# A change to a kernel

A Trainium2 kernel in Tile. Each change is traced through the code before it is run; then its result is given, and at the end why.

## The inputs

The reference program's inputs, by name, type and shape:

~~~text
L0_attn_x: float32 [8, 512, 128]
L0_attn_W_in: float32 [4, 128, 776]
L0_attn_conv_w: float32 [4, 512, 4]
L0_attn_conv_b: float32 [4, 512]
L0_attn_dt_bias: float32 [4, 8]
L0_attn_A_log: float32 [4, 8]
L0_attn_D: float32 [4, 8]
L0_attn_gate_norm_w: float32 [4, 256]
L0_attn_W_out: float32 [4, 256, 128]
L0_attn_block_norm_w: float32 [4, 128]
L0_attn_final_norm_w: float32 [128]
L0_ffn_norm_weight: float32 [128]
L0_ffn_router_w: float32 [8, 128]
L0_ffn_sw1: float32 [128, 512]
L0_ffn_sb1: float32 [512]
L0_ffn_sw2: float32 [512, 128]
L0_ffn_sb2: float32 [128]
L0_ffn_ew1: float32 [8, 128, 512]
L0_ffn_eb1: float32 [8, 512]
L0_ffn_ew2: float32 [8, 512, 128]
L0_ffn_eb2: float32 [8, 128]
L0_c: float32 [8, 128]
L0_wmod: float32 [128, 768]
~~~

## The kernel

This version passes the check below. Parts that the changes do not touch are left out, as marked.

~~~python
from contextlib import ExitStack
import concourse.bass as bass
import concourse.tile as tile
from concourse import mybir
from concourse._compat import with_exitstack
from concourse.masks import make_identity
F32 = mybir.dt.float32
AF = mybir.ActivationFunctionType
ALU = mybir.AluOpType
AX = mybir.AxisListType
PSUM = bass.MemoryType.PSUM
P = 128
# ... lines 13 to 18 stand in the diff
    ctx: ExitStack,
    tc: tile.TileContext,
    x: bass.AP,
    W_in: bass.AP,
    conv_w: bass.AP,
    conv_b: bass.AP,
    dt_bias: bass.AP,
    A_log: bass.AP,
    D: bass.AP,
    gate_w: bass.AP,
    W_out: bass.AP,
    block_w: bass.AP,
    final_w: bass.AP,
    ffn_w: bass.AP,
    router_w: bass.AP,
    sw1: bass.AP,
    sb1: bass.AP,
    sw2: bass.AP,
    sb2: bass.AP,
    ew1: bass.AP,
    eb1: bass.AP,
    ew2: bass.AP,
    eb2: bass.AP,
    c: bass.AP,
    wmod: bass.AP,
    out: bass.AP,
):
    nc = tc.nc
    B, L, DM = x.shape
    NL, _, NPROJ = W_in.shape
    DI = W_out.shape[1]
    NH = D.shape[1]
    E, _, FH = ew1.shape
    NC = L // Q
    NB = DI // P
    NX = NB + 2
    KT = conv_w.shape[2]
    HB = P // HD
# ... lines 57 to 62 stand in the diff
    norm = ctx.enter_context(tc.tile_pool(name="norm", bufs=2))
    cT = const.tile([P, B], F32, name="cT")
    wm = const.tile([P, 6 * DM], F32, name="wm")
    bw = const.tile([P, NL], F32, name="bw")
    gw = const.tile([P, NL, NB], F32, name="gw")
    cw = const.tile([P, NL, NX, KT], F32, name="cw")
    cbias = const.tile([P, NL, NX], F32, name="cbias")
    dtb = const.tile([P, NL, NH], F32, name="dtb")
    negA = const.tile([P, NL, NH], F32, name="negA")
    Dch = const.tile([P, NL, NB], F32, name="Dch")
    fw = const.tile([P, DM], F32, name="fw")
    nw = const.tile([P, 1], F32, name="nw")
    hs = {}
    with nc.allow_non_contiguous_dma(reason="small parameters, laid out once"):
        nc.scalar.dma_start(cT, c.rearrange("b d -> d b"))
        nc.scalar.dma_start(wm, wmod)
        nc.gpsimd.dma_start(bw, block_w.rearrange("l p -> p l"))
        nc.gpsimd.dma_start(cw, conv_w.rearrange("l (k p) t -> p l k t", p=P))
        nc.gpsimd.dma_start(cbias, conv_b.rearrange("l (k p) -> p l k", p=P))
    ident = const.tile([P, P], F32, name="ident")
    make_identity(nc, ident)
    ones = const.tile([P, P], F32, name="ones")
    nc.gpsimd.memset(ones, 1.0)
    upto = const.tile([P, P], F32, name="upto")
# ... lines 87 to 92 stand in the diff
    nc.scalar.activation(sc, cT, AF.Silu)
    scb = const.tile([P, B, P], F32, name="scb")
    nc.vector.tensor_copy(scb, sc.unsqueeze(2).to_broadcast([P, B, P]))
    with nc.allow_non_contiguous_dma(reason="small parameters, laid out once"):
        nc.gpsimd.dma_start(
            dtb.rearrange("p l h -> p (l h)"),
# ... lines 99 to 110 left out
        nc.gpsimd.dma_start(fw, final_w.partition_broadcast(P))
        nc.gpsimd.dma_start(nw, ffn_w.unsqueeze(1))
    def step(gen):
        return gen is not None and next(gen, gen) is not gen
    def finish(gen):
        while step(gen):
            pass
# ... lines 118 to 123 stand in the diff
        rs = small.tile([P, NC], F32, tag="rs", name=f"rs{name}")
        for s in range(NC):
            nc.vector.bn_stats(st[:, s, :], xt[:, s, :])
        for s in range(NC):
            nc.vector.bn_aggr(mv[:, s, :], st[:, s, :])
        yield
        rsqrt(rs, mv[:, :, 1], 1.0, 1e-5)
        yield
        for s in range(NC):
            nc.vector.tensor_scalar(
                ht[:, s, :], xt[:, s, :], mv[:, s, 0:1], rs[:, s : s + 1], ALU.subtract, ALU.mult
            )
        nc.vector.tensor_mul(ht, ht, scale.unsqueeze(1).to_broadcast([P, NC, DM]))
        nc.vector.tensor_add(ht, ht, shift.unsqueeze(1).to_broadcast([P, NC, DM]))
        yield
# ... lines 139 to 147 stand in the diff
        yield
        hn = norm.tile([P, NC, DM], F32, tag="hn", name=f"hn{name}")
        for s in range(NC):
            nc.scalar.activation(hn[:, s, :], ht[:, s, :], AF.Copy, scale=rs[:, s : s + 1])
        for _ in range(rest):
            yield
        pt = bank(f"pt{name}")
        for s in range(NC):
            nc.tensor.transpose(pt[:, s * P : (s + 1) * P], hn[:, s, :], ident)
        hT = pool.tile([P, L], F32, tag="hT", name=f"hT{name}")
# ... lines 158 to 181 stand in the diff
        Wi, Wo, dg = {}, {}, {}
        hT, sz, xbc, px, pz = {}, {}, {}, {}, {}
        vs, us, rr, ww, dts, aa, pcs, cums, edec, dtd, crow, ecum = ({} for _ in range(12))
        dV, Ms, xTs, xds, xes, pg, py, st, gs, sqs, po = ({} for _ in range(11))
        def load_weights(l):
            Wi[l] = wp.tile([P, NPROJ], F32, tag="Wi", name=f"Wi{l}")
            nc.sync.dma_start(Wi[l], W_in[l])
            Wo[l] = wp.tile([P, NB, DM], F32, tag="Wo", name=f"Wo{l}")
            nc.sync.dma_start(Wo[l], W_out[l].rearrange("(k p) m -> p k m", p=P))
        def scale_weights(l):
            dg[l] = wp.tile([P, NB, P], F32, tag="dg", name=f"dg{l}")
            for k in range(NB):
# ... lines 194 to 205 stand in the diff
            hs[b] = ht
            yield from layernorm_mod(xt, md[:, 1, :], md[:, 0, :], ht, f"A{b}")
            yield from rms_transposed(b, 1e-5, bw[:, 0:1], f"A{b}", pbank, htp)
            hT[b] = hTs.pop(b)
        def renorm(u):
            l, b = divmod(u, B)
            yield from rms_transposed(b, 1e-5, bw[:, l + 1 : l + 2], f"_{u}", pbank, htp, NC - 2)
            hT[u + B] = hTs.pop(b)
        def project_x(v, k):
            l = v // B
            px[v, k] = pbank(f"px{v}_{k}")
            c0 = DI + k * P
            nc.tensor.matmul(px[v, k][:, :L], Wi[l][:, c0 : c0 + P], hT[v], start=True, stop=True)
        def project_z(v):
            l = v // B
            for k in range(NB):
                pz[v, k] = pbank(f"pz{v}_{k}")
                nc.tensor.matmul(pz[v, k][:, :L], Wi[l][:, k * P : (k + 1) * P], hT[v], start=True, stop=True)
        def conv_first(v, k):
# ... lines 225 to 227 left out
            nc.scalar.activation(
# ... lines 229 to 231 left out
                bias=cbias[:, l, k : k + 1],
                scale=cw[:, l, k, KT - 1 : KT],
# ... lines 234 to 244 left out
        def silu(v):
            sz[v] = szp.tile([P, NB, L], F32, tag="sz", name=f"sz{v}")
            for k in range(NB):
                nc.scalar.activation(sz[v][:, k, :], pz.pop((v, k))[:, :L], AF.Silu)
            nc.scalar.activation(xbc[v], xbc[v], AF.Silu)
        def project_dt(v):
            l = v // B
            g, bi = divmod(v, GROUP)
            pp = pbank(f"pdt{v}")
            for s in range(NC):
                nc.tensor.matmul(
                    pp[:, s * NH : (s + 1) * NH], hT[v][:, s * P : (s + 1) * P], Wi[l][:, DT0:], start=True, stop=True
                )
            if bi == 0:
                vs[g] = grp.tile([P, GROUP, n], F32, tag="v", name=f"v{g}")
            nc.vector.tensor_add(
                vs[g][:, bi, :].rearrange("p (s h) -> p s h", h=NH),
                pp[:, :n].rearrange("p (s h) -> p s h", h=NH),
# ... lines 263 to 269 stand in the diff
            m = GROUP * n
# ... lines 271 to 278 stand in the diff
            nc.vector.tensor_mul(r, q[:, 1, :], rec)
            nc.vector.tensor_mul(q[:, 2, :], q[:, 1, :], rec)
            nc.vector.scalar_tensor_tensor(w, q[:, 2, :], 0.25, r, ALU.mult, ALU.mult)
        def softplus_c(g):
            m = GROUP * n
            w = ww[g]
            u = pbank(f"spc{g}")[:, :m]
            nc.vector.tensor_scalar(u, w, 1.0 / 15, 1.0 / 13, ALU.mult, ALU.add)
            nc.vector.tensor_mul(u, u, w)
            for k in range(5, 2, -1):
                to = us[g] if k == 3 else u
                nc.vector.scalar_tensor_tensor(to, u, 1.0 / (2 * k + 1), w, ALU.add, ALU.mult)
        def softplus_d(g):
            l = g * GROUP // B
            m = GROUP * n
            r, w, v = rr.pop(g), ww.pop(g), vs.pop(g).rearrange("p g n -> p (g n)")
            u = pbank(f"spd{g}")[:, :m]
# ... lines 296 to 315 left out
        def sums_b(g):
            m = GROUP * n
            pc = pcs.pop(g)
            cums[g] = grp.tile([P, m], F32, tag="cum", name=f"cum{g}")
# ... lines 320 to 335 left out
        def decay_rows(i):
            u, s, g, h0 = where(i)
            dV[i] = df.tile([P, NH, Q], F32, tag="dV", name=f"dV{i}")
# ... lines 339 to 353 left out
        def decay_mask(i):
            nc.gpsimd.affine_select(
                out=dV[i],
                in_=dV[i],
                pattern=[[0, NH], [1, Q]],
                compare_op=ALU.is_ge,
                fill=-200.0,
                base=0,
                channel_multiplier=-1,
# ... lines 363 to 368 left out
        def transposes(i):
# ... lines 370 to 372 left out
            pt = psX.tile([P, 512], F32, tag="x", name=f"ptx{i}")
            for k in range(w // P):
                nc.tensor.transpose(pt[:, k * P : (k + 1) * P], xbc[u][:, k, t], ident)
            xTs[i] = w3.tile([P, DI + P], F32, tag="xT", name=f"xT{i}")
            nc.scalar.copy(xTs[i][:, :w], pt[:, :w])
        def weigh(i):
            u, s, g, h0 = where(i)
            xv = xTs[i][:, :DI].rearrange("p (h d) -> p h d", d=HD)
            xds[i] = w3.tile([P, NH, HD], F32, tag="xd", name=f"xd{i}")
            nc.gpsimd.tensor_mul(xds[i], xv, dts[g][:, h0 : h0 + NH].unsqueeze(2).to_broadcast([P, NH, HD]))
            if s < NC - 1:
                xes[i] = wk.tile([P, NH, HD], F32, tag="xe", name=f"xe{i}")
                nc.gpsimd.tensor_mul(
                    xes[i], xv, dtd[g][:, h0 : h0 + NH].unsqueeze(2).to_broadcast([P, NH, HD])
                )
        def gram(i):
            u, s, g, h0 = where(i)
            t = item_slice(i)
# ... lines 391 to 398 stand in the diff
            py[i] = psY.tile([P, 2 * NB, Q], F32, tag="y", name=f"py{i}")
            if s:
                for k in range(NB):
                    nc.tensor.matmul(
                        py[i][:, k, :],
                        st[i - 1][:, k * P : (k + 1) * P],
                        xbc[u][:, NB + 1, t],
# ... lines 406 to 409 left out
            if s < NC - 1:
                nc.tensor.matmul(
                    py[i][:, NB:, :],
                    xTs[i][:, DI:],
                    xes.pop(i).rearrange("p h d -> p (h d)"),
                    start=(s == 0),
                    stop=True,
                    skip_group_check=True,
                )
            xTs.pop(i)
        def state_decay(i):
# ... lines 421 to 427 stand in the diff
                    st[i - 1].rearrange("p (h d) -> p h d", d=HD),
                    edec[g][:, 1, h0 : h0 + NH].unsqueeze(2).to_broadcast([P, NH, HD]),
                )
        def state_next(i):
            u, s, g, h0 = where(i)
            if s:
                nc.vector.tensor_mul(py[i][:, :NB, :], py[i][:, :NB, :], ecum[u][:, :, s - 1, :])
            if s == NC - 1:
                return
            new = py[i][:, NB:, :].rearrange("p k q -> p (k q)")
            if s == 0:
                nc.scalar.copy(st[i], new)
            else:
                nc.vector.tensor_add(st[i], st[i], new)
        def chunk_out(i):
            u, s, g, h0 = where(i)
            l = u // B
            t = item_slice(i)
            xd, M = xds.pop(i), Ms.pop(i)
            for k in range(NB):
# ... lines 448 to 455 left out
                for j in range(HB):
                    h = k * HB + j
                    nc.tensor.matmul(
                        py[i][j * HD : (j + 1) * HD, k, :],
                        xd[:, h, :],
                        M[:, h, :],
                        start=False,
                        stop=True,
                        skip_group_check=True,
# ... lines 465 to 471 stand in the diff
            nc.scalar.activation(sqs[i], gs[i], AF.Square)
        def project_out(i):
            l = i // NC // B
            g, sq = gs.pop(i), sqs.pop(i)
            pp = psO.tile([P, 512], F32, tag="o", name=f"po{i}")
            for k in range(NB):
                nc.tensor.matmul(pp[:, DM : DM + 1], sq[:, k, :], ones[:, 0:1], start=(k == 0), stop=(k == NB - 1))
            for k in range(NB):
                nc.tensor.matmul(pp[:, :DM], g[:, k, :], Wo[l][:, k, :], start=(k == 0), stop=(k == NB - 1))
            po[i] = pp
        def out_scale(i):
            rs = small.tile([P, 1], F32, tag="rg", name=f"rg{i}")
            nc.vector.tensor_scalar(rs, po[i][:, DM : DM + 1], 1.0 / DI, 1e-5, ALU.mult, ALU.add)
            nc.gpsimd.tensor_tensor(rs, rs, mhalf[:, 0:1], ALU.pow)
            po[i] = po[i], rs
        def out_add(i):
            pp, rs = po.pop(i)
            b, s = i // NC % B, i % NC
            nc.vector.scalar_tensor_tensor(hs[b][:, s, :], pp[:, :DM], rs, hs[b][:, s, :], ALU.mult, ALU.add)
        def item(i):
            return 0 <= i < NI
        def unit(v):
            return 0 <= v < U
        def group_stages(p, stages):
            for stage, late in stages:
                q, r = divmod(p - late, NC)
                if r == 0 and unit(q) and q % GROUP == GROUP - 1:
                    stage(q // GROUP)
        actx.enter_context(tc.manual_schedule())
# ... lines 501 to 506 stand in the diff
            if (p + 2 * NC) % (NC * B) == 0 and unit(p // NC + 2):
                load_weights((p // NC + 2) // B)
            if p % (NC * B) == NC and unit(v):
                scale_weights(v // B)
            if p == NC:
                nc.scalar.activation(negA, negA, AF.Exp)
                nc.scalar.mul(negA, negA, -1.0)
            if (p + EARLY) % NC == 0 and 0 <= (p + EARLY) // NC < B:
                gens[(p + EARLY) // NC] = enter((p + EARLY) // NC)
            if t % NC == 3 and unit(t // NC - 1) and t // NC - 1 + B < U:
                gens[t // NC - 1 + B] = renorm(t // NC - 1)
# ... lines 518 to 553 left out
            if unit(vc):
                conv_tap(vc, jc, 2)
                conv_tap(vc, jc, 3)
                px.pop((vc, jc))
            for key in list(gens):
                if not step(gens[key]):
                    del gens[key]
            if j == 1 and unit(v):
                project_dt(v)
            group_stages(p, ((softplus_a, 2), (softplus_b, 3), (softplus_c, 5), (softplus_d, 6), (sums_b, 7)))
            if unit(v):
                project_x(v, j)
                conv_first(v, j)
            if j == 0 and unit(v - 1):
# ... lines 568 to 726 stand in the diff
    "L0_attn_conv_w",
    "L0_attn_conv_b",
    "L0_attn_dt_bias",
    "L0_attn_A_log",
    "L0_attn_D",
# ... lines 732 to 748 left out
def kernel(**inputs):
# ... lines 750 to 756 left out
    for name in _INS:
        a = _np.ascontiguousarray(inputs[name])
        arrays[f"in_{name}_dram"] = a
        args.append(
            nc.dram_tensor(f"in_{name}_dram", a.shape, _mybir.dt.from_np(a.dtype), kind="ExternalInput").ap()
        )
    shape = inputs["L0_attn_x"].shape
    args.append(nc.dram_tensor("out_0_dram", shape, _mybir.dt.float32, kind="ExternalOutput").ap())
# ... lines 765 to 768 left out
~~~

## The check

Each version is built for the chip and then run in the instruction-level simulator with its race detector on. The run must end, and the outputs must be finite and agree with the reference within bounds. A version can fail by a data race, a semaphore race, a deadlock, NaN or inf, wrong values, a read of memory that it has not written, or a refusal by the build. The simulator fills memory that was never written with NaN and refuses most reads of bytes that still belong to an earlier tile. Tile gives a tile its slot at its first write; tiles of one tag take their slots in the order in which the code first writes them, while other ready work may be reordered; a deadlock over slots is found when the kernel is built. The race detector takes semaphore waits and drains, with what follows from them, as order. Queue order serves between TensorE's matmuls and transposes, except in the row-tile case below; on another engine it does not order a compute instruction's write after an earlier compute instruction's read, whatever the distance. It also counts as data races, when nothing orders them, two engines on one PSUM bank and 32-partition quadrant, reads included; two matmuls from different row tiles of one tiling mode into one bank and quadrant; and two Pool instructions in which different Q7 cores both read or both write the same 16 partitions, the cores being counted from each operand's start partition. A wait on an engine's compute instruction covers its earlier compute instructions. Most reads of SBUF or PSUM bytes last written under another tensor's name are refused, padding included.

## Change 1, to the kernel above

~~~diff
--- before.py
+++ after.py
@@ -13,6 +13,7 @@
 Q = 128
 HD = 32
 GROUP = 2
+TT = 256
 LEAD = 4
 @with_exitstack
 def adaln_mamba_moe(
@@ -57,6 +58,10 @@
     FK = FH // P
     DT0 = NPROJ - NH
     E1 = E + 1
+    T = B * L
+    ER = T
+    NT = (2 * T + E * (TT - 1)) // TT
+    RW = DM + 2
     const = ctx.enter_context(tc.tile_pool(name="const", bufs=1))
     stay = ctx.enter_context(tc.tile_pool(name="stay", bufs=B))
     small = ctx.enter_context(tc.tile_pool(name="small", bufs=4))
@@ -87,6 +92,7 @@
     nc.gpsimd.affine_select(
         out=upto, in_=ones, pattern=[[1, P]], compare_op=ALU.is_ge, fill=0.0, base=0, channel_multiplier=-1
     )
+    unread = const.tile([P, DM], F32, name="unread")
     mhalf = const.tile([P, NC], F32, name="mhalf")
     nc.gpsimd.memset(mhalf, -0.5)
     sc = const.tile([P, B], F32, name="sc")
@@ -118,6 +124,9 @@
     def rsqrt(dst, src, scale, eps):
         nc.gpsimd.tensor_scalar(dst, src, scale, eps, ALU.mult, ALU.add)
         nc.gpsimd.tensor_tensor(dst, dst, mhalf[:, : dst.shape[1]], ALU.pow)
+    def squares(ht, ss):
+        for s in range(NC):
+            nc.scalar.activation(unread, ht[:, s, :], AF.Square, accum_out=ss[:, s : s + 1])
     def layernorm_mod(xt, scale, shift, ht, name):
         st = small.tile([P, NC, 6], F32, tag="st", name=f"st{name}")
         mv = small.tile([P, NC, 2], F32, tag="mv", name=f"mv{name}")
@@ -139,9 +148,7 @@
     def rms_transposed(b, eps, wcol, name, bank, pool, rest=1):
         ht = hs[b]
         ss = small.tile([P, NC], F32, tag="ss", name=f"ss{name}")
-        sq = norm.tile([P, NC, DM], F32, tag="hn", name=f"sqh{name}")
-        for s in range(NC):
-            nc.scalar.activation(sq[:, s, :], ht[:, s, :], AF.Square, accum_out=ss[:, s : s + 1])
+        squares(ht, ss)
         yield
         rs = small.tile([P, NC], F32, tag="rs", name=f"rr{name}")
         rsqrt(rs, ss, 1.0 / DM, eps)
@@ -158,24 +165,190 @@
         nc.scalar.activation(hT, pt[:, :L], AF.Copy, scale=wcol)
         hTs[b] = hT
     hTs = {}
+    fp = ctx.enter_context(tc.tile_pool(name="fp", bufs=1))
+    fx = ctx.enter_context(tc.tile_pool(name="fx", bufs=B))
+    frow = ctx.enter_context(tc.tile_pool(name="frow", bufs=3))
+    f1 = ctx.enter_context(tc.tile_pool(name="f1", bufs=1))
+    f2 = ctx.enter_context(tc.tile_pool(name="f2", bufs=2))
+    lists = ctx.enter_context(tc.tile_pool(name="lists", bufs=1, space=bass.MemoryType.DRAM))
+    rwT = fp.tile([P, E], F32, name="rwT")
+    b1 = fp.tile([P, E1, FK], F32, name="b1")
+    b2 = fp.tile([E1, DM], F32, name="b2")
+    w1s = fp.tile([P, FH], F32, name="w1s")
+    w2s = fp.tile([P, FK, DM], F32, name="w2s")
+    rank = fp.tile([P, E], F32, name="rank")
+    below = fp.tile([P, P], F32, name="below")
+    base = fp.tile([P, NC, E], F32, name="base")
+    tok = fp.tile([P, NC], F32, name="tok")
+    blank = fp.tile([P, 2, RW], F32, name="blank")
+    taken = [fp.tile([P, E], F32, name="cum0")]
+    xg = lists.tile([E * ER + TT, RW], F32, name="xg")
+    yg = lists.tile([2 * T + TT, DM], F32, name="yg")
+    def prepare_experts():
+        with nc.allow_non_contiguous_dma(reason="small parameters, laid out once"):
+            nc.sync.dma_start(rwT, router_w.rearrange("e d -> d e"))
+            nc.sync.dma_start(b1[:, :E, :], eb1.rearrange("e (k p) -> p e k", p=P))
+            nc.sync.dma_start(b1[:, E, :], sb1.rearrange("(k p) -> p k", p=P))
+        nc.sync.dma_start(b2[:E, :], eb2)
+        nc.sync.dma_start(b2[E:, :], sb2.unsqueeze(0))
+        nc.sync.dma_start(w1s, sw1)
+        nc.sync.dma_start(w2s, sw2.rearrange("(k p) o -> p k o", p=P))
+        for e in range(E):
+            nc.gpsimd.memset(rank[:, e : e + 1], float(E - e))
+            nc.gpsimd.memset(base[:, :, e], float(e * ER))
+        nc.gpsimd.memset(taken[0], 0.0)
+        nc.gpsimd.memset(blank, 0.0)
+        exact = dict(allow_small_or_imprecise_dtypes=True)
+        yield
+        nc.gpsimd.tensor_sub(below, upto, ident)
+        nc.gpsimd.iota(tok, pattern=[[1, NC]], base=0, channel_multiplier=NC, **exact)
+        nc.gpsimd.iota(blank[:, :, DM + 1], pattern=[[1, 2]], base=2 * T, channel_multiplier=2, **exact)
+        for e in range(E + 1):
+            yield
+            n = ER if e < E else TT
+            nc.sync.dma_start(
+                xg[e * ER : e * ER + n, :].rearrange("(n p s) w -> p n (s w)", p=P, s=2),
+                blank.rearrange("p s w -> p (s w)").unsqueeze(1).to_broadcast([P, n // TT, 2 * RW]),
+            )
+        yield
+    gbs, xs, shared_in, scatters, late = {}, {}, {}, [], {}
+    def rejoin(b):
+        pm = pbank(f"pmF{b}")
+        nc.tensor.matmul(pm[:, : 4 * DM], scb[:, b, :], wm[:, 2 * DM :], start=True, stop=True)
+        pv = pm[:, : 4 * DM].rearrange("p (k d) -> p k d", d=DM)
+        gates = pv[:, 0:4:3, :]
+        yield
+        h = hs[b]
+        md = norm.tile([P, 2, DM], F32, tag="md", name=f"mdF{b}")
+        mag = f1.tile([P, 2, DM], F32, tag="mag", name=f"mag{b}")
+        sgn = f1.tile([P, 2, DM], F32, tag="sgn", name=f"sgn{b}")
+        nc.scalar.activation(mag, gates, AF.Abs)
+        nc.scalar.copy(md[:, 0, :], pv[:, 1, :])
+        nc.scalar.activation(md[:, 1, :], pv[:, 2, :], AF.Copy, bias=1.0)
+        ss = small.tile([P, NC], F32, tag="ss", name=f"ssF{b}")
+        squares(h, ss)
+        yield
+        nc.vector.tensor_scalar(sgn, gates, 0.0, 2.0, ALU.is_ge, ALU.mult)
+        nc.vector.tensor_scalar_max(mag, mag, 0.25)
+        gb = fx.tile([P, DM], F32, tag="gb", name=f"gb{b}")
+        gbs[b] = gb
+        ga = f1.tile([P, DM], F32, tag="ga", name=f"ga{b}")
+        nc.vector.scalar_tensor_tensor(ga, sgn[:, 0, :], -1.0, mag[:, 0, :], ALU.add, ALU.mult)
+        nc.vector.scalar_tensor_tensor(gb, sgn[:, 1, :], -1.0, mag[:, 1, :], ALU.add, ALU.mult)
+        nc.vector.tensor_mul(ga, ga, fw)
+        rs = small.tile([P, NC], F32, tag="rs", name=f"rrF{b}")
+        rsqrt(rs, ss, 1.0 / DM, 1e-5)
+        yield
+        for s in range(NC):
+            nc.vector.scalar_tensor_tensor(h[:, s, :], h[:, s, :], rs[:, s : s + 1], ga, ALU.mult, ALU.mult)
+        nc.vector.tensor_add(xs[b], xs[b], h)
+        yield from layernorm_mod(xs[b], md[:, 1, :], md[:, 0, :], h, f"F{b}")
+        ss = small.tile([P, NC], F32, tag="ss", name=f"ssG{b}")
+        squares(h, ss)
+        yield
+        rs = small.tile([P, NC], F32, tag="rs", name=f"rrG{b}")
+        rsqrt(rs, ss, 1.0 / DM, 1e-8)
+        yield
+        rows = [frow.tile([P, NC, RW], F32, tag=f"row{c}", name=f"row{c}_{b}") for c in range(2)]
+        for s in range(NC):
+            nc.scalar.activation(rows[0][:, s, :DM], h[:, s, :], AF.Copy, scale=rs[:, s : s + 1])
+        yield
+        pt = pbank(f"ptF{b}")
+        for s in range(NC):
+            nc.tensor.transpose(pt[:, s * P : (s + 1) * P], rows[0][:, s, :DM], ident)
+        nc.vector.tensor_copy(rows[1][:, :, :DM], rows[0][:, :, :DM])
+        yield
+        hT = h.rearrange("p s d -> p (s d)")
+        nc.scalar.activation(hT, pt[:, :L], AF.Copy, scale=nw)
+        yield
+        pr = pbank(f"pr{b}")
+        for s in range(NC):
+            nc.tensor.matmul(pr[:, s * E : (s + 1) * E], hT[:, s * P : (s + 1) * P], rwT, start=True, stop=True)
+        yield
+        def t3(tag):
+            return f2.tile([P, NC, E], F32, tag=tag, name=f"{tag}{b}")
+        def t2(tag):
+            return f2.tile([P, NC], F32, tag=tag, name=f"{tag}{b}")
+        def wide(col):
+            return col.unsqueeze(2).to_broadcast([P, NC, E])
+        p = t3("prob")
+        nc.scalar.activation(p.rearrange("p s e -> p (s e)"), pr[:, : NC * E], AF.Exp, scale=-1.0)
+        yield
+        rk = rank.unsqueeze(1).to_broadcast([P, NC, E])
+        nc.vector.tensor_scalar_add(p, p, 1.0)
+        nc.vector.reciprocal(p, p)
+        def first_largest(src, n):
+            m, r, oh = t2(f"m{n}"), t2(f"r{n}"), t3(f"oh{n}")
+            nc.vector.tensor_reduce(m, src, AX.X, ALU.max)
+            nc.vector.tensor_tensor(oh, src, wide(m), ALU.is_equal)
+            nc.vector.tensor_mul(oh, oh, rk)
+            nc.vector.tensor_reduce(r, oh, AX.X, ALU.max)
+            nc.vector.tensor_tensor(oh, oh, wide(r), ALU.is_equal)
+            return m, oh
+        m1, oh1 = first_largest(p, 1)
+        rest = t3("rest")
+        nc.vector.scalar_tensor_tensor(rest, oh1, -2.0, p, ALU.mult, ALU.add)
+        m2, oh2 = first_largest(rest, 2)
+        mx, before = t3("mx"), t3("before")
+        nc.vector.tensor_add(mx, oh1, oh2)
+        nc.vector.tensor_copy(before[:, 0, :], taken[b])
+        for s in range(1, NC):
+            nc.vector.tensor_add(before[:, s, :], before[:, s - 1, :], mx[:, s - 1, :])
+        taken.append(fp.tile([P, E], F32, name=f"cum{b + 1}"))
+        nc.vector.tensor_add(taken[b + 1], before[:, NC - 1, :], mx[:, NC - 1, :])
+        yield
+        den = t2("den")
+        nc.vector.scalar_tensor_tensor(den, m1, 1e-6, m2, ALU.add, ALU.add)
+        nc.vector.reciprocal(den, den)
+        cm = fx.tile([P, NC, E1], F32, tag="cm", name=f"cm{b}")
+        nc.vector.memset(cm[:, :, E:], 1.0)
+        nc.vector.tensor_mul(p, mx, p)
+        nc.vector.tensor_mul(cm[:, :, :E], p, wide(den))
+        for c, m in enumerate((m1, m2)):
+            nc.vector.tensor_mul(rows[c][:, :, DM], m, den)
+            nc.vector.tensor_scalar_add(rows[c][:, :, DM + 1], tok, float(c * T + b * L))
+        pp = pbank(f"pos{b}")
+        n = NC * E
+        nc.tensor.matmul(pp[:, :n], below, mx.rearrange("p s e -> p (s e)"), start=True, stop=False)
+        nc.tensor.matmul(pp[:, :n], ones, before.rearrange("p s e -> p (s e)"), start=False, stop=True)
+        yield
+        pos = t3("pos")
+        nc.vector.tensor_add(pos, pp[:, :n].rearrange("p (s e) -> p s e", e=E), base)
+        for c, oh in enumerate((oh1, oh2)):
+            at = t2(f"at{c}")
+            nc.vector.tensor_mul(oh, oh, pos)
+            nc.vector.tensor_reduce(at, oh, AX.X, ALU.add)
+            ix = frow.tile([P, NC], mybir.dt.uint32, tag=f"ix{c}", name=f"ix{c}_{b}")
+            nc.vector.tensor_copy(ix, at)
+            for s in range(NC):
+                scatters.append((xg, rows[c][:, s, :], ix[:, s : s + 1], "rows"))
+        shared_in[b] = hT, cm
+        yield
+    def scatter(to, of, ix, group):
+        i = nc.gpsimd.indirect_dma_start(
+            out=to, out_offset=bass.IndirectOffsetOnAxis(ap=ix, axis=0), in_=of, in_offset=None
+        )
+        tc.declare_no_dep(i.ins, group=group, reason="the rows that they write are distinct")
+        tc.add_to_no_dep_group(group, i.ins)
+    front = ctx.enter_context(ExitStack())
+    psP = front.enter_context(tc.tile_pool(name="psP", bufs=3, space=PSUM))
+    def pbank(name):
+        return psP.tile([P, 512], F32, tag="p", name=name)
     with ExitStack() as actx:
         wp = actx.enter_context(tc.tile_pool(name="wp", bufs=2))
-        xin = actx.enter_context(tc.tile_pool(name="xin", bufs=4))
         htp = actx.enter_context(tc.tile_pool(name="htp", bufs=4))
-        szp = actx.enter_context(tc.tile_pool(name="szp", bufs=5))
-        xbp = actx.enter_context(tc.tile_pool(name="xbp", bufs=6))
+        szp = actx.enter_context(tc.tile_pool(name="szp", bufs=4))
+        xbp = actx.enter_context(tc.tile_pool(name="xbp", bufs=5))
         grp = actx.enter_context(tc.tile_pool(name="grp", bufs=3))
+        one = actx.enter_context(tc.tile_pool(name="one", bufs=1))
         wk = actx.enter_context(tc.tile_pool(name="wk", bufs=2))
         w3 = actx.enter_context(tc.tile_pool(name="w3", bufs=3))
         df = actx.enter_context(tc.tile_pool(name="df", bufs=6))
         rows = actx.enter_context(tc.tile_pool(name="rows", bufs=3, space=bass.MemoryType.DRAM))
-        psP = actx.enter_context(tc.tile_pool(name="psP", bufs=3, space=PSUM))
         psX = actx.enter_context(tc.tile_pool(name="psX", bufs=1, space=PSUM))
         psG = actx.enter_context(tc.tile_pool(name="psG", bufs=1, space=PSUM))
         psY = actx.enter_context(tc.tile_pool(name="psY", bufs=2, space=PSUM))
         psO = actx.enter_context(tc.tile_pool(name="psO", bufs=1, space=PSUM))
-        def pbank(name):
-            return psP.tile([P, 512], F32, tag="p", name=name)
         U = NL * B
         NI = U * NC
         n = NC * NH
@@ -194,12 +367,12 @@
                 nc.gpsimd.tensor_scalar_mul(Wo[l][:, k, :], Wo[l][:, k, :], gw[:, l, k : k + 1])
                 nc.gpsimd.tensor_scalar_mul(dg[l][:, k, :], ident, Dch[:, l, k : k + 1])
         def enter(b):
-            xt = xin.tile([P, NC, DM], F32, tag="x", name=f"x{b}")
+            xs[b] = xt = fx.tile([P, NC, DM], F32, tag="x", name=f"x{b}")
             nc.sync.dma_start(xt, x[b].rearrange("(s p) d -> p s d", p=P))
             yield
             pm = pbank(f"pmA{b}")
             nc.tensor.matmul(pm[:, : 2 * DM], scb[:, b, :], wm[:, : 2 * DM], start=True, stop=True)
-            md = xin.tile([P, 2, DM], F32, tag="md", name=f"mdA{b}")
+            md = norm.tile([P, 2, DM], F32, tag="md", name=f"mdA{b}")
             nc.scalar.copy(md[:, 0, :], pm[:, :DM])
             nc.scalar.activation(md[:, 1, :], pm[:, DM : 2 * DM], AF.Copy, bias=1.0)
             ht = stay.tile([P, NC, DM], F32, tag="h", name=f"h{b}")
@@ -263,7 +436,7 @@
                 dtb[:, l, :].unsqueeze(1).to_broadcast([P, NC, NH]),
             )
         def softplus_a(g):
-            us[g] = u = grp.tile([P, GROUP * n], F32, tag="u", name=f"u{g}")
+            us[g] = u = one.tile([P, GROUP * n], F32, tag="u", name=f"u{g}")
             nc.scalar.activation(u, vs[g].rearrange("p g n -> p (g n)"), AF.Abs)
             nc.scalar.activation(u, u, AF.Exp, scale=-1.0)
         def softplus_b(g):
@@ -271,8 +444,8 @@
             u = us[g]
             q = pbank(f"spb{g}").rearrange("p (k m) -> p k m", m=m)
             rec = wk.tile([P, m], F32, tag="rec", name=f"rec{g}")
-            rr[g] = r = grp.tile([P, m], F32, tag="r", name=f"r{g}")
-            ww[g] = w = grp.tile([P, m], F32, tag="w", name=f"w{g}")
+            rr[g] = r = one.tile([P, m], F32, tag="r", name=f"r{g}")
+            ww[g] = w = one.tile([P, m], F32, tag="w", name=f"w{g}")
             nc.vector.tensor_scalar_add(q[:, 0, :], u, 2.0)
             nc.vector.reciprocal(rec, q[:, 0, :])
             nc.vector.tensor_scalar_mul(q[:, 1, :], u, 2.0)
@@ -391,8 +564,8 @@
             pg[i] = psG.tile([P, Q], F32, tag="g", name=f"pg{i}")
             nc.tensor.matmul(pg[i], xbc[u][:, NB, t], xbc[u][:, NB + 1, t], start=True, stop=True)
         def mix(i):
-            Ms[i] = wk.tile([P, NH, Q], F32, tag="M", name=f"M{i}")
-            nc.vector.tensor_mul(Ms[i], dV.pop(i), pg.pop(i).unsqueeze(1).to_broadcast([P, NH, Q]))
+            Ms[i] = dV.pop(i)
+            nc.vector.tensor_mul(Ms[i], Ms[i], pg.pop(i).unsqueeze(1).to_broadcast([P, NH, Q]))
         def state_out(i):
             u, s, g, h0 = where(i)
             t = item_slice(i)
@@ -421,7 +594,7 @@
             u, s, g, h0 = where(i)
             if s == NC - 1:
                 return
-            st[i] = w3.tile([P, DI], F32, tag="st", name=f"st{i}")
+            st[i] = wk.tile([P, DI], F32, tag="st", name=f"st{i}")
             if s:
                 nc.gpsimd.tensor_mul(
                     st[i].rearrange("p (h d) -> p h d", d=HD),
@@ -465,7 +638,7 @@
                     )
         def gate(i):
             u, s, g, h0 = where(i)
-            gs[i] = w3.tile([P, NB, Q], F32, tag="g", name=f"g{i}")
+            gs[i] = wk.tile([P, NB, Q], F32, tag="g", name=f"g{i}")
             nc.vector.tensor_mul(gs[i], py.pop(i)[:, :NB, :], sz[u][:, :, item_slice(i)])
         def square(i):
             sqs[i] = wk.tile([P, NB, Q], F32, tag="sq", name=f"sq{i}")
@@ -501,6 +674,13 @@
         gens = {}
         EARLY = 8
         for t in range(-NC * LEAD - EARLY, NI + 4):
+            if t == NC:
+                gens["experts"] = prepare_experts()
+            b, s = divmod(t - NC * (U - B) - NC - 2, NC)
+            if s == 0 and 0 <= b < B:
+                gens[U + b] = rejoin(b)
+            if scatters:
+                scatter(*scatters.pop(0))
             p = t + NC * LEAD
             v, j = divmod(p, NC)
             vc, jc = divmod(p - 1, NC)
@@ -568,159 +748,181 @@
                 project_z(v - 1)
             if item(t + 4):
                 decay_rows(t + 4)
-    fp = ctx.enter_context(tc.tile_pool(name="fp", bufs=1))
-    f2 = ctx.enter_context(tc.tile_pool(name="f2", bufs=2))
-    fx = ctx.enter_context(tc.tile_pool(name="fx", bufs=3))
-    psA = ctx.enter_context(tc.tile_pool(name="psA", bufs=4, space=PSUM))
-    psD = ctx.enter_context(tc.tile_pool(name="psD", bufs=2, space=PSUM))
+    fc = ctx.enter_context(tc.tile_pool(name="fc", bufs=1))
+    fh = ctx.enter_context(tc.tile_pool(name="fh", bufs=2))
+    fw3 = ctx.enter_context(tc.tile_pool(name="fw3", bufs=4))
+    psS = front.enter_context(tc.tile_pool(name="psS", bufs=2, space=PSUM))
+    def shared(b):
+        hT, cm = shared_in.pop(b)
+        pc = pbank(f"pcm{b}")
+        for s in range(NC):
+            nc.tensor.matmul(pc[:E1, s * P : (s + 1) * P], cm[:, s, :], ident, start=True, stop=True)
+        cmT = fh.tile([E1, L], F32, tag="cmT", name=f"cmT{b}")
+        nc.scalar.copy(cmT, pc[:E1, :L])
+        hd = fh.tile([P, FK, L], F32, tag="hds", name=f"hds{b}")
+        for k in range(FK):
+            ph = pbank(f"phs{b}_{k}")
+            nc.tensor.matmul(ph[:, :L], w1s[:, k * P : (k + 1) * P], hT, start=True, stop=True)
+            if k % 2:
+                nc.vector.tensor_scalar(hd[:, k, :], ph[:, :L], b1[:, E, k : k + 1], 0.0, ALU.add, ALU.max)
+            else:
+                nc.scalar.activation(hd[:, k, :], ph[:, :L], AF.Relu, bias=b1[:, E, k : k + 1])
+            yield
+        pe = psS.tile([P, NC, DM], F32, tag="d", name=f"pes{b}")
+        for s in range(NC):
+            t = slice(s * P, (s + 1) * P)
+            nc.tensor.matmul(pe[:, s, :], cmT[:, t], b2, start=True, stop=False)
+            for k in range(FK):
+                nc.tensor.matmul(pe[:, s, :], hd[:, k, t], w2s[:, k, :], start=False, stop=(k == FK - 1))
+            yield
+        acc = fh.tile([P, NC, DM], F32, tag="acc", name=f"acc{b}")
+        nc.vector.tensor_mul(acc, pe, gbs[b].unsqueeze(1).to_broadcast([P, NC, DM]))
+        nc.gpsimd.tensor_add(xs[b], xs[b], acc)
+    exact = dict(allow_small_or_imprecise_dtypes=True)
+    ahead = fc.tile([P, E, ER // TT], F32, name="ahead")
+    nc.gpsimd.iota(ahead, pattern=[[0, E], [TT, ER // TT]], base=0, channel_multiplier=0, **exact)
+    tiles = fc.tile([P, NT, E], F32, name="tiles")
+    nc.gpsimd.iota(tiles, pattern=[[1, NT], [0, E]], base=0, channel_multiplier=0, **exact)
+    tab = {}
+    def tables():
+        pn = pbank("pn")
+        nc.tensor.matmul(pn[:, :E], ones, taken[B], start=True, stop=True)
+        yield
+        full = fc.tile([P, E, ER // TT], F32, name="full")
+        nc.vector.tensor_tensor(
+            full, pn[:, :E].unsqueeze(2).to_broadcast([P, E, ER // TT]), ahead, ALU.is_gt
+        )
+        c = fc.tile([P, E], F32, name="c")
+        nc.vector.tensor_reduce(c, full, AX.X, ALU.add)
+        ends = fc.tile([P, E], F32, name="ends")
+        nc.vector.tensor_copy(ends, c)
+        for e in range(1, E):
+            nc.vector.tensor_add(ends[:, e : e + 1], ends[:, e - 1 : e], c[:, e : e + 1])
+        starts = fc.tile([P, E], F32, name="starts")
+        nc.vector.tensor_sub(starts, ends, c)
+        def wide(v):
+            return v.unsqueeze(1).to_broadcast([P, NT, E])
+        mine, past = (fc.tile([P, NT, E], F32, name=n) for n in ("mine", "past"))
+        nc.vector.tensor_tensor(past, tiles, wide(ends), ALU.is_ge)
+        nc.vector.tensor_tensor(mine, tiles, wide(starts), ALU.is_ge)
+        nc.vector.tensor_sub(mine, mine, past)
+        at, ex, row = (fc.tile([P, NT], F32, name=n) for n in ("at", "ex", "row"))
+        nc.vector.tensor_reduce(ex, past, AX.X, ALU.add)
+        nc.vector.tensor_tensor(past, tiles, wide(starts), ALU.subtract)
+        nc.vector.tensor_mul(past, past, mine)
+        nc.vector.tensor_reduce(at, past, AX.X, ALU.add)
+        nc.vector.tensor_scalar_mul(row, ex, float(ER))
+        nc.vector.scalar_tensor_tensor(row, at, float(TT), row, ALU.mult, ALU.add)
+        nc.vector.tensor_scalar_min(ex, ex, float(E - 1))
+        tab["to"] = to = fc.tile([P, 2, NT], mybir.dt.int32, name="to")
+        nc.vector.tensor_copy(to[:1, 0, :], ex[:1])
+        nc.vector.tensor_copy(to[:1, 1, :], row[:1])
+        yield
+        tab["b1"] = bs = fc.tile([P, NT, FK], F32, name="bs")
+        for k in range(FK):
+            nc.vector.tensor_mul(past, mine, wide(b1[:, :E, k]))
+            nc.vector.tensor_reduce(bs[:, :, k], past, AX.X, ALU.add)
+            yield
     def bank(name):
         return psA.tile([P, 512], F32, tag="a", name=name)
-    rwT = fp.tile([P, E], F32, name="rwT")
-    w1 = fp.tile([P, E1, FH], F32, name="w1")
-    b1 = fp.tile([P, E1, FK], F32, name="b1")
-    w2 = fp.tile([P, E1, FK, DM], F32, name="w2")
-    b2 = fp.tile([E1, DM], F32, name="b2")
-    with nc.allow_non_contiguous_dma(reason="small parameters, laid out once"):
-        nc.sync.dma_start(rwT, router_w.rearrange("e d -> d e"))
-        nc.sync.dma_start(b1[:, :E, :], eb1.rearrange("e (k p) -> p e k", p=P))
-        nc.sync.dma_start(b1[:, E, :], sb1.rearrange("(k p) -> p k", p=P))
-    nc.sync.dma_start(b2[:E, :], eb2)
-    nc.sync.dma_start(b2[E:, :], sb2.unsqueeze(0))
-    nc.sync.dma_start(w1[:, E, :], sw1)
-    nc.sync.dma_start(w2[:, E, :, :], sw2.rearrange("(k p) o -> p k o", p=P))
-    for e in range(E):
-        nc.sync.dma_start(w1[:, e, :], ew1[e])
-        nc.sync.dma_start(w2[:, e, :, :], ew2[e].rearrange("(k p) o -> p k o", p=P))
-    rank = fp.tile([P, E], F32, name="rank")
-    for e in range(E):
-        nc.gpsimd.memset(rank[:, e : e + 1], float(E - e))
-    gbs, xs = {}, {}
-    def rejoin(b):
-        xs[b] = fx.tile([P, NC, DM], F32, tag="x", name=f"xF{b}")
-        nc.sync.dma_start(xs[b], x[b].rearrange("(s p) d -> p s d", p=P))
-        pm = bank(f"pmF{b}")
-        nc.tensor.matmul(pm[:, : 4 * DM], scb[:, b, :], wm[:, 2 * DM :], start=True, stop=True)
-        pv = pm[:, : 4 * DM].rearrange("p (k d) -> p k d", d=DM)
-        gates = pv[:, 0:4:3, :]
-        sgn = f2.tile([P, 2, DM], F32, tag="sgn", name=f"sgn{b}")
-        nc.vector.tensor_scalar(sgn, gates, 0.0, 2.0, ALU.is_ge, ALU.mult)
-        mag = f2.tile([P, 2, DM], F32, tag="mag", name=f"mag{b}")
-        nc.scalar.activation(mag, gates, AF.Abs)
-        nc.vector.tensor_scalar_max(mag, mag, 0.25)
-        gb = f2.tile([P, DM], F32, tag="gb", name=f"gb{b}")
-        gbs[b] = gb
-        ga = f2.tile([P, DM], F32, tag="ga", name=f"ga{b}")
-        nc.vector.scalar_tensor_tensor(ga, sgn[:, 0, :], -1.0, mag[:, 0, :], ALU.add, ALU.mult)
-        nc.vector.scalar_tensor_tensor(gb, sgn[:, 1, :], -1.0, mag[:, 1, :], ALU.add, ALU.mult)
-        nc.vector.tensor_mul(ga, ga, fw)
-        md = norm.tile([P, 2, DM], F32, tag="md", name=f"mdF{b}")
-        nc.scalar.copy(md[:, 0, :], pv[:, 1, :])
-        nc.vector.tensor_scalar_add(md[:, 1, :], pv[:, 2, :], 1.0)
-        sq = norm.tile([P, NC, DM], F32, tag="hn", name=f"sqF{b}")
-        nc.scalar.activation(sq, hs[b], AF.Square)
-        ss = small.tile([P, NC], F32, tag="ss", name=f"ssF{b}")
-        nc.vector.tensor_reduce(ss, sq, AX.X, ALU.add)
-        rs = small.tile([P, NC], F32, tag="rs", name=f"rrF{b}")
-        rsqrt(rs, ss, 1.0 / DM, 1e-5)
-        yield
-        for s in range(NC):
-            nc.vector.scalar_tensor_tensor(
-                hs[b][:, s, :], hs[b][:, s, :], rs[:, s : s + 1], ga, ALU.mult, ALU.mult
-            )
-        nc.vector.tensor_add(xs[b], xs[b], hs[b])
-        yield from layernorm_mod(xs[b], md[:, 1, :], md[:, 0, :], hs[b], f"F{b}")
-        yield from rms_transposed(b, 1e-8, nw, f"F{b}", bank, fx)
-        yield
-        yield from route(b)
-    def route(b):
-        pr = bank(f"pr{b}")
-        for s in range(NC):
-            nc.tensor.matmul(
-                pr[:, s * E : (s + 1) * E], hTs[b][:, s * P : (s + 1) * P], rwT, start=True, stop=True
-            )
-        def t3(tag):
-            return f2.tile([P, NC, E], F32, tag=tag, name=f"{tag}{b}")
-        def t2(tag):
-            return f2.tile([P, NC], F32, tag=tag, name=f"{tag}{b}")
-        def wide(col):
-            return col.unsqueeze(2).to_broadcast([P, NC, E])
-        rk = rank.unsqueeze(1).to_broadcast([P, NC, E])
-        p = t3("prob")
-        nc.scalar.activation(p.rearrange("p s e -> p (s e)"), pr[:, : NC * E], AF.Exp, scale=-1.0)
-        yield
-        nc.vector.tensor_scalar_add(p, p, 1.0)
-        nc.vector.reciprocal(p, p)
-        def first_largest(src, n):
-            m, r, oh = t2(f"m{n}"), t2(f"r{n}"), t3(f"oh{n}")
-            nc.vector.tensor_reduce(m, src, AX.X, ALU.max)
-            nc.vector.tensor_tensor(oh, src, wide(m), ALU.is_equal)
-            nc.vector.tensor_mul(oh, oh, rk)
-            nc.vector.tensor_reduce(r, oh, AX.X, ALU.max)
-            nc.vector.tensor_tensor(oh, oh, wide(r), ALU.is_equal)
-            return m, oh
-        m1, oh1 = first_largest(p, 1)
-        rest = t3("rest")
-        nc.vector.scalar_tensor_tensor(rest, oh1, -2.0, p, ALU.mult, ALU.add)
-        m2, oh2 = first_largest(rest, 2)
-        den = t2("den")
-        nc.vector.scalar_tensor_tensor(den, m1, 1e-6, m2, ALU.add, ALU.add)
-        nc.vector.reciprocal(den, den)
-        cm = f2.tile([P, NC, E1], F32, tag="cm", name=f"cm{b}")
-        nc.gpsimd.memset(cm[:, :, E:], 1.0)
-        nc.vector.tensor_add(oh1, oh1, oh2)
-        nc.vector.tensor_mul(oh1, oh1, p)
-        nc.vector.tensor_mul(cm[:, :, :E], oh1, wide(den))
-        yield
-        pc = bank(f"pcm{b}")
-        for s in range(NC):
-            nc.tensor.matmul(pc[:E1, s * P : (s + 1) * P], cm[:, s, :], ident, start=True, stop=True)
-        cmT = f2.tile([E1, L], F32, tag="cmT", name=f"cmT{b}")
-        nc.scalar.copy(cmT, pc[:E1, :L])
-        routes[b] = cm, cmT
-    routes = {}
-    finish(rejoin(0))
-    for b in range(B):
-        cm, cmT = routes.pop(b)
-        acc = f2.tile([P, NC, DM], F32, tag="acc", name=f"acc{b}")
-        def hidden(e):
-            hd = f2.tile([P, FK, L], F32, tag="hd", name=f"hd{b}_{e}")
+    xts, w1x, w2x, rows_in, hds = {}, {}, {}, {}, {}
+    def fetch(j):
+        to = tab["to"]
+        e = nc.sync.value_load(to[:1, 0, j : j + 1], min_val=0, max_val=E - 1)
+        r = nc.sync.value_load(to[:1, 1, j : j + 1], min_val=0, max_val=E * ER)
+        w1x[j] = fw3.tile([P, FH], F32, tag="w1", name=f"w1_{j}")
+        nc.sync.dma_start(w1x[j], ew1[bass.ds(e, 1)].rearrange("o d h -> d (o h)"))
+        rows_in[j] = fw3.tile([P, 2, RW], F32, tag="rows", name=f"rows{j}")
+        nc.sync.dma_start(rows_in[j], xg[bass.ds(r, TT), :].rearrange("(p s) w -> p s w", s=2))
+        w2x[j] = fw3.tile([P, FK, DM], F32, tag="w2", name=f"w2_{j}")
+        nc.sync.dma_start(w2x[j], ew2[bass.ds(e, 1)].rearrange("o (k p) d -> p (o k) d", p=P))
+    def turn(j):
+        pt = psT.tile([P, 2, P], F32, tag="t", name=f"pt{j}")
+        for s in range(2):
+            nc.tensor.transpose(pt[:, s, :], rows_in[j][:, s, :DM], ident)
+        xts[j] = fh.tile([P, TT], F32, tag="xt", name=f"xt{j}")
+        nc.scalar.activation(xts[j], pt.rearrange("p s t -> p (s t)"), AF.Copy, scale=nw)
+    def hidden(j):
+        hds[j] = hd = fh.tile([P, FK, TT], F32, tag="hd", name=f"hd{j}")
+        xt, w1 = xts.pop(j), w1x.pop(j)
+        for half in range(2):
+            ph = bank(f"ph{j}_{half}").rearrange("p (k t) -> p k t", t=TT)
+            ks = range(half * FK // 2, (half + 1) * FK // 2)
+            for i, k in enumerate(ks):
+                nc.tensor.matmul(ph[:, i, :], w1[:, k * P : (k + 1) * P], xt, start=True, stop=True)
+            for i, k in enumerate(ks):
+                bias = tab["b1"][:, j, k : k + 1]
+                if half:
+                    nc.vector.tensor_scalar(hd[:, k, :], ph[:, i, :], bias, 0.0, ALU.add, ALU.max)
+                else:
+                    nc.scalar.activation(hd[:, k, :], ph[:, i, :], AF.Relu, bias=bias)
+    def combine(j):
+        hd, w2, rows = hds.pop(j), w2x.pop(j), rows_in.pop(j)
+        pe = psD.tile([P, 2, DM], F32, tag="d", name=f"pe{j}")
+        for s in range(2):
             for k in range(FK):
-                ph = bank(f"ph{b}_{e}_{k}")
-                nc.tensor.matmul(ph[:, :L], w1[:, e, k * P : (k + 1) * P], hTs[b], start=True, stop=True)
-                if k % 2:
-                    nc.vector.tensor_scalar(hd[:, k, :], ph[:, :L], b1[:, e, k : k + 1], 0.0, ALU.add, ALU.max)
-                else:
-                    nc.scalar.activation(hd[:, k, :], ph[:, :L], AF.Relu, bias=b1[:, e, k : k + 1])
-            return hd
-        def combine(e, hd):
-            pe = psD.tile([P, NC, DM], F32, tag="d", name=f"pe{b}_{e}")
-            for s in range(NC):
-                t = slice(s * P, (s + 1) * P)
-                if e == E:
-                    nc.tensor.matmul(pe[:, s, :], cmT[:, t], b2, start=True, stop=False)
-                for k in range(FK):
-                    nc.tensor.matmul(
-                        pe[:, s, :], hd[:, k, t], w2[:, e, k, :], start=(k == 0 and e < E), stop=(k == FK - 1)
-                    )
-            if e == E:
-                nc.scalar.copy(acc, pe)
-            else:
-                for s in range(NC):
-                    nc.vector.scalar_tensor_tensor(
-                        acc[:, s, :], pe[:, s, :], cm[:, s, e : e + 1], acc[:, s, :], ALU.mult, ALU.add
-                    )
-        coming = rejoin(b + 1) if b + 1 < B else None
-        order = [E, *range(E)]
-        hd = hidden(order[0])
-        for i, e in enumerate(order):
-            nxt = hidden(order[i + 1]) if i + 1 < len(order) else None
-            combine(e, hd)
-            hd = nxt
-            step(coming)
-        finish(coming)
-        nc.vector.tensor_mul(acc, acc, gbs[b].unsqueeze(1).to_broadcast([P, NC, DM]))
-        nc.vector.tensor_add(acc, acc, xs[b])
-        nc.sync.dma_start(out[b].rearrange("(s p) d -> p s d", p=P), acc)
+                nc.tensor.matmul(
+                    pe[:, s, :], hd[:, k, s * P : (s + 1) * P], w2[:, k, :], start=(k == 0), stop=(k == FK - 1)
+                )
+        ix = fh.tile([P, 2], mybir.dt.uint32, tag="ix", name=f"ix_{j}")
+        nc.vector.tensor_copy(ix, rows[:, :, DM + 1])
+        y = fh.tile([P, 2, DM], F32, tag="y", name=f"y{j}")
+        for s in range(2):
+            nc.vector.tensor_scalar_mul(y[:, s, :], pe[:, s, :], rows[:, s, DM : DM + 1])
+        for s in range(2):
+            scatter(yg, y[:, s, :], ix[:, s : s + 1], "results")
+    with tc.manual_schedule():
+        first = None
+        tail = [iter(rejoin_left) for rejoin_left in gens.values()]
+        making = None
+        b = 0
+        while True:
+            for g in list(tail):
+                if not step(g):
+                    tail.remove(g)
+            for _ in range(2):
+                if scatters:
+                    scatter(*scatters.pop(0))
+            if making is None and b < B and b in shared_in:
+                making = shared(b)
+                b += 1
+            if making is not None and not step(making):
+                making = None
+            if not tail and not tab:
+                tab["steps"] = tables()
+            if "steps" in tab and not step(tab["steps"]):
+                tab["steps"] = None
+            if not tail and making is None and b == B and not scatters and tab.get("steps", 0) is None:
+                break
+        front.close()
+        psT = ctx.enter_context(tc.tile_pool(name="psT", bufs=2, space=PSUM))
+        psA = ctx.enter_context(tc.tile_pool(name="psA", bufs=4, space=PSUM))
+        psD = ctx.enter_context(tc.tile_pool(name="psD", bufs=2, space=PSUM))
+        for j in range(3):
+            fetch(j)
+        turn(0)
+        turn(1)
+        hidden(0)
+        for j in range(NT):
+            if j + 3 < NT:
+                fetch(j + 3)
+            if j + 1 < NT:
+                hidden(j + 1)
+            if j + 2 < NT:
+                turn(j + 2)
+            combine(j)
+        for b in range(B):
+            ys = []
+            for c in range(2):
+                y = fw3.tile([P, NC, DM], F32, tag=f"y{c}", name=f"y{c}_{b}")
+                r = c * T + b * L
+                eng = nc.sync if c else nc.scalar
+                eng.dma_start(y, yg[r : r + L, :].rearrange("(p s) d -> p s d", s=NC))
+                ys.append(y)
+            nc.vector.tensor_add(ys[0], ys[0], ys[1])
+            nc.vector.tensor_mul(ys[0], ys[0], gbs[b].unsqueeze(1).to_broadcast([P, NC, DM]))
+            nc.vector.tensor_add(xs[b], xs[b], ys[0])
+            nc.sync.dma_start(out[b].rearrange("(s p) d -> p s d", p=P), xs[b])
 _INS = [
     "L0_attn_x",
     "L0_attn_W_in",
~~~

### Trace

1. Inventory, in diff order.
- Constants: TT=256, T=B·L, ER=T, NT, RW=DM+2. `unread` is a write-only square output, and `squares` replaces the `hn`-tag scratch.
- Pools now opened before the scan: fp, fx (bufs=B), frow (bufs=3), f1, f2 and DRAM `lists` (xg, yg). `prepare_experts` blanks xg.
- `rejoin` is rewritten to route tokens and queue indirect row writes in `scatters`. `scatter` puts them in no-dep groups.
- psP moves to `front`. szp, xbp, st and g lose slots; u, r and w move to one slot. M overwrites dV in place.
- The main loop starts rejoin generators and issues one scatter per trip.
- The tail adds shared expert, tables, fetch/turn/hidden/combine, a scatter into yg and a final gather.

2. Sizes. `t % NC == 3` can hold only for NC ≥ 4, and `px[v, k][:, :L]` lies in a 512-column bank, so L ≤ 512. Hence NC=4. `wm[:, 2*DM:]` fills 4·DM ≤ 512 columns, and P=128 rows of weights go with DM=128. For B: renorm(u) starts at t=4u+7. Its steps are squares, rsqrt, hn, a pause (rest=2), then the transposes, so `hT[u+B]` appears at t=4u+11. `project_x(u+B, 0)` runs at p=4(u+B), i.e. t=4(u+B)−16, and indexes `hT[v]`. So 4B−16 ≥ 11, giving B ≥ 7 when NL > 1, as `bw[:, l+1]` and the two weight slots suggest. The runs below use B=8.

3. PSUM. The scan holds psP 3, X 1, G 1, Y 2, O 1, which is 8 banks if NB=2. The routing end holds psP 3 + psS 2, and after `front.close()` there are T 2 + A 4 + D 2 = 8. Each pe is 1 KiB or one bank at most. No overflow shows.

4. Token order. `tok[p,s] = 4p+s`, while x is loaded as `(s p)`. Is the output scrambled? yg is read back as `"(p s) d -> p s d"`, the same private numbering, so each result meets its own partition and s.

5. Positions. `below = upto − ident` is 1 for k<m, so the first matmul counts earlier partitions. `ones` with `before` adds earlier s and earlier batches. rejoin(b+1) reads `taken[b+1]` four trips after rejoin(b) appends it. Rows within an expert are distinct; blanking precedes the scatters and is outside their group.

6. First read of h by rejoin. It starts at t=(u+1)·4+2, but `squares(h, ss)` is its second step, at (u+1)·4+3. That is the trip in which renorm reads the same state in the passing kernel, so the last out_add is already written.

7. Stages of rejoin, counted by yields: S1 pm; S2 md and squares; S3 rsqrt on Pool; S4–S6 layernorm; S7 squares; S8 rsqrt; S9 ScalarE writes `rows[0]`; S10 transposes and VectorE writes `rows[1]`; S11 hT; S12 pr; S13 Exp; S14 choices; S15 pp; S16 appends 2·NC=8 scatters, c=0 first. The psP window of pm (S1–S3) meets one pt and one pp of older generators: three banks, which fits.

8. Do the frow slots last? Tags `row0` and `row1` have three slots, so `row0_4` needs `row0_1` released, which needs its four scatters. With NI=4U, rejoin(b) starts at t=NI−26+4b. Each trip issues only `scatter(*scatters.pop(0))`, once, while eight are appended per four trips.

9. By hand for b=0: S16 falls at NI−11. Its eight scatters are issued at the tops of trips NI−10 to NI−3. For b=1: S16 at NI−7, behind b=0 in the list, so its four c=0 scatters are issued at NI−2, NI−1, NI and NI+1. For b=4: start NI−10, S9 at NI−2. So the ScalarE write `nc.scalar.activation(rows[0][:, s, :DM], ...)` of row0_4 is written in trip NI−2, and needs a scatter that the code issues on Pool in trip NI+1.

10. Can Pool reach that scatter while ScalarE stands there? rejoin(6) starts at NI−2. Its S2 in NI−1 places `squares(h, ss)` on ScalarE, behind the stopped write. Its S3 in NI places `rsqrt(rs, ss, ...)` on Pool, needing that ss. This Pool instruction precedes the scatter of NI+1. The cycle is: row0_4 write → release of row0_1 → scatter at NI+1 → rsqrt of rejoin(6) → squares of rejoin(6) → row0_4 write. If ScalarE and GpSimd keep the written order, neither engine can step over its head instruction. The loop is inside `actx.enter_context(tc.manual_schedule())`, which suggests queues in written order; how far it permits reordering is not printed.

11. Would a smaller B escape? At B=4 rejoin(0) reaches S16 in the tail, where two scatters go per pass, and eight are out before row0_3 is needed. Step 2 excludes B=4 when NL > 1. A larger B only lengthens the backlog.

12. Dump rows of yg. Padding rows carry index `2T + 2p + s`, distinct inside one tile only. Unused tiles all take row E·ER, so neighbours j and j+1 both write rows 2T onward. `declare_no_dep` says "the rows that they write are distinct", which is false here. The y tag with two slots orders j+2 after j, but nothing printed orders j+1 after j, and the skill's DMA page says two DMAs through the same engine are not ordered. This is a second candidate, met only in simulation.

13. Remaining places. `unread` is written by ScalarE alone. `to[:1]` is written before value_load. `mix` in place reads and writes dV at equal positions. Tables use at most one PSUM input per VectorE instruction. SBUF totals cannot be formed, as the shapes are not all printed.

14. Weighing. The slot cycle of steps 9–10 would be found at the build, before the dump-row race of step 12 can be seen. It rests on B=8 or more and on written order being kept. The forecast is a deadlock over the row slots, with a DRAM data race as the next possibility.

Verdict before the run: it deadlocks (chance of passing: 24 in 100).

### Result

The version deadlocked.

~~~text
DeadlockException: Deadlock detected!
Tile po122_9925 (needed by I-9926, InstMatmult from kernel.py::651) is waiting for a slot of tag 'o' of pool 'psO' (bufs=1); all of that tag's slots are held by po121_9823.
Tile row1_3_9784 (needed by I-9877, InstTensorCopy from kernel.py::259) is waiting for a slot of tag 'row1' of pool 'frow' (bufs=3); all of that tag's slots are held by row1_0_8762, row1_1_9078, row1_2_9440.
If the tiles on a line above must be live at the same time, raise bufs= for their tag or give some of them another tag.
  line 967, in kernel: with _tile.TileContext(nc) as tc:
~~~

## Trying a fix

Step 8 names the backlog, but the message shows an earlier victim than step 9's row0_4. `row1_3` needs the slot of `row1_0`. rejoin(3) starts at NI−14, so its VectorE copy into `row1_3` comes at NI−5. The scatters of `row1_0` are the second four of rejoin(0) and leave at NI−6 to NI−3, one per trip. Pool reaches the last one only after the `pow` of `out_scale` in trip NI−4, which needs a VectorE result queued behind the stopped copy. `po121` is read by that stopped VectorE queue too, so `po122` likely waits as a consequence. The single `scatter(*scatters.pop(0))` of the main loop set this off. A repair must issue eight scatters per four trips, as they are appended; more row slots would only postpone the growing backlog. The tail already issues two per pass.

~~~diff
--- before.py
+++ after.py
@@ -680,6 +680,7 @@
             if s == 0 and 0 <= b < B:
                 gens[U + b] = rejoin(b)
-            if scatters:
-                scatter(*scatters.pop(0))
+            for _ in range(2):
+                if scatters:
+                    scatter(*scatters.pop(0))
             p = t + NC * LEAD
             v, j = divmod(p, NC)
~~~

The scatters of rejoin(0) now leave at NI−10 to NI−7, before `row1_3` is written at NI−5. `row0_4` at NI−2 needs scatters of NI−6 and NI−5, and each later batch, through the tail, keeps the same spacing. No space is added. The remaining risk is what the deadlock hid: the padding rows of yg shared by neighbouring tiles in step 12, or a wrong value. A pass is somewhat more likely than not. Chance of passing: 66 in 100.

The patched version failed with a data race.

~~~text
RaceCondition: Single-core race (core 0)
WRITE(yg_137) without proper synchronization with prior op WRITE(yg_137) that updates DMASW0_49 to 304, but this WRITE only waited on DMASW0_49 >= 288. Both are SDMA packets (numbered per (queue, engine) ring, over the whole run, in the order their producers registered them): prior is packet #144 on SWDGE queue 0 (qPoolDynamic) engine 12; current is packet #146 on SWDGE queue 0 (qPoolDynamic) engine 12: same ring (engine 12), but no packet from #144 up to (not including) #146 carries DMB or WB, and a bit on the later packet itself orders nothing before it. Remedy: DMB or WB on the earlier pack [cut]
[cut]
~~~

### A second try, on top of the first

The first fault is gone: the build ends and the run reaches the yg writes, where the race hidden by it, step 12's, shows. Packets #144 and #146 of engine 12 both write `yg_137`; the later write waited on DMASW0_49 >= 288, the prior one ends at 304. Each tile issues two scatters, so a distance of two matches the same s of tiles j and j+1, if each scatter has one packet per ring. Their padding rows carry the same indices 2T + 2p + s, while the "results" group removes the order between them. Neighbours need disjoint dump rows; the two slots of `y` already order j+2 after j through the scatter's completion. Shifting padding indices of odd tiles by TT, with TT more rows in yg, supplies this and keeps the scatters overlapping. The xg rows are distinct already.

~~~diff
--- before.py
+++ after.py
@@ -184,5 +184,5 @@
     taken = [fp.tile([P, E], F32, name="cum0")]
     xg = lists.tile([E * ER + TT, RW], F32, name="xg")
-    yg = lists.tile([2 * T + TT, DM], F32, name="yg")
+    yg = lists.tile([2 * T + 2 * TT, DM], F32, name="yg")
     def prepare_experts():
         with nc.allow_non_contiguous_dma(reason="small parameters, laid out once"):
@@ -867,4 +867,8 @@
                 )
         ix = fh.tile([P, 2], mybir.dt.uint32, tag="ix", name=f"ix_{j}")
+        if j % 2:
+            pad = fh.tile([P, 2], F32, tag="pad", name=f"pad_{j}")
+            nc.vector.tensor_scalar(pad, rows[:, :, DM + 1], float(2 * T), float(TT), ALU.is_ge, ALU.mult)
+            nc.vector.tensor_add(rows[:, :, DM + 1], rows[:, :, DM + 1], pad)
         nc.vector.tensor_copy(ix, rows[:, :, DM + 1])
         y = fh.tile([P, 2, DM], F32, tag="y", name=f"y{j}")
~~~

Real indices stay below 2T and are not shifted, so the final gather is unchanged. Padding of even tiles lands in the first TT dump rows, that of odd tiles in the next TT, and tiles of equal parity are ordered by the wait for a `y` slot. The new tile is two columns wide in two slots. The risk is that the detector sees a further conflict in yg, or a later fault in the final gather. Chance of passing: 77 in 100.

The patched version passed the check.

The run confirms that two scatters per trip and the odd tiles' separate dump rows pass the check; the patched version was not run on a chip. Both patches cure their faults; they spend TT more yg rows, a two-column `pad` tile in two slots, and two small VectorE steps for each odd tile. The first cause's "in trip NI−4" for `out_scale` guesses at left-out calls. "would only postpone the growing backlog" is false as a count of trips: at the inferred B=8 the tail drains two per pass, so five slots per row tag, space in SBUF aside, would reach it. "A repair must issue eight scatters per four trips" is too strict for the same reason. "Neighbours need disjoint dump rows" is too strict as well, since a wait between the scatters of neighbouring tiles would also do.

## Why change 1 failed

A tile waits while all slots of its tag are held, as the first message says, so code that queues the last use of a slot for later issue must either issue it before the write that takes the slot again, or make sure that nothing which the last use has to wait for depends on that write. No `frow` rows stood on these lines before the change: the earlier version kept every expert's weights in SBUF and scattered nothing.

The second fault has its own rule. Two writes through one queue of one DMA engine are not ordered against each other, and nothing is ordered across engines; the Trainium skill's DMA page leaves only the completion semaphore. A no-dep group removes that wait, so it is sound only where the rows in flight together differ. The choice rows do. The padding rows of neighbouring tiles did not, although the final gather never reads them.

On a chip. The build stops while the instructions are being ordered, so no program exists and nothing reaches a chip.

The trace in hindsight. The mechanism was right, the tile wrong. Steps 8 and 9 decided it: three slots, eight scatters per four trips, one issued per trip. Step 10 is false in "The cycle is: row0_4 write": the reported wait is row1_3, written by VectorE in NI−5, three trips before row0_4 at NI−2. The trace tested only c=0, never c=1; the c=0 scatters of batch 0 end at NI−7, in time for row0_3 at NI−6. Its Pool link, the rsqrt of `rejoin(6)`, comes later than this cycle. Order under `manual_schedule()` and B were inferred from partial lines; the results are consistent with both. Step 12 held: its shared dump rows were the second fault, hidden until the deadlock was gone, and the patched version separates them.

To carry over. When a pool's slots are released by work queued for later issue, compute for every tag the trip of the releasing issue and the trip of the write that reuses the slot, including the tag drained last. Where the release comes later, look for work ahead of it that needs the waiting write. Before a declaration removes the order between writes, check the padding rows too.
